# A change to a kernel

A Trainium2 kernel in raw Bass. Each change is traced through the code before it is run; then its result is given, and at the end why.

## The inputs

The reference program's inputs, by name, type and shape:

~~~text
x: float32 [4, 512, 512]
ctx_1024: float32 [4, 512, 256]
L0_xattn_Wq: float32 [512, 512]
L0_xattn_bq: float32 [512]
L0_xattn_Wk: float32 [256, 512]
L0_xattn_bk: float32 [512]
L0_xattn_Wv: float32 [256, 512]
L0_xattn_bv: float32 [512]
L0_xattn_Wkv_dca: float32 [256, 1024]
L0_xattn_bkv_dca: float32 [1024]
L0_xattn_qn_w: float32 [32]
L0_xattn_qn_b: float32 [32]
L0_xattn_kn_w: float32 [32]
L0_xattn_kn_b: float32 [32]
L0_xattn_kn_dca_w: float32 [32]
L0_xattn_kn_dca_b: float32 [32]
L0_xattn_Wo: float32 [512, 512]
L0_xattn_bo: float32 [512]
L0_ffn_Wr: float32 [512, 7]
L0_ffn_br: float32 [7]
L0_ffn_gate_bias: float32 [7]
L0_ffn_Wup: float32 [7, 512, 512]
L0_ffn_bup: float32 [7, 512]
L0_ffn_Wgate: float32 [7, 512, 512]
L0_ffn_bgate: float32 [7, 512]
L0_ffn_Wdown: float32 [7, 512, 512]
L0_ffn_bdown: float32 [7, 512]
L0_ffn_Wsu: float32 [512, 512]
L0_ffn_bsu: float32 [512]
L0_ffn_Wsg: float32 [512, 512]
L0_ffn_bsg: float32 [512]
L0_ffn_Wsd: float32 [512, 512]
L0_ffn_bsd: float32 [512]
~~~

## The kernel

This version passes the check below. Parts that the changes do not touch are left out, as marked.

~~~python
from contextlib import ExitStack
import numpy as np
import concourse.bass as bass
from concourse import mybir
F32 = mybir.dt.float32
F16 = mybir.dt.float16
BF16 = mybir.dt.bfloat16
I32 = mybir.dt.int32
U32 = mybir.dt.uint32
ALU = mybir.AluOpType
ACT = mybir.ActivationFunctionType
AX = mybir.AxisListType
ds = bass.ds
P = 128
B = 4
S = 512
D = 512
C = 256
H = 16
HD = D // H
NDCA = 16
NMAIN = S - NDCA
TB = S // P
NT = B * TB
KD = D // P
KC = C // P
CH = D // P
E = 7
NM = 3
TOP = 2
NBLK = (B * S * TOP + E * (P - 1)) // P
# ... lines 32 to 34 left out
WS = 16.0
# ... lines 36 to 38 left out
VSEG = 5
PAIR = 2
UNROLL = 4
E_EARLY = 2
# ... lines 43 to 48 stand in the diff
    if isinstance(value, int) and value <= 0:
        return
    eng.wait_ge(sem, value)
class Map:
    def __init__(self, nc, base, limit):
        self.nc, self.at, self.limit = nc, base, limit
    def __call__(self, name, shape, dt):
        size = int(np.prod(shape[1:])) * (2 if dt in (F16, BF16) else 4)
# ... lines 57 to 60 left out
def build(nc, t, out, upto=99, dbg=None):
    ctx = ExitStack()
    mine = []
    def sem(name):
        mine.append(nc.alloc_semaphore(name=name))
        return mine[-1]
# ... lines 67 to 72 left out
    with ctx:
# ... lines 74 to 81 left out
        w_exp = nc.alloc_sbuf_tensor_at("w_exp", [P, 2 * E, NM, 2, KD // 2, D], F16, offset=SBUF_LO)
        late_sb = Map(nc, SBUF_LO + 2 * PER_E, SBUF_LO + 3 * PER_E)
        xT_late = late_sb("xT_late", [P, B // 2, KD, 2, S], F16)
# ... lines 85 to 90 left out
        ident = const("ident", [P, P], F32)
        ident_b = const("ident_b", [P, P], BF16)
        ones = const("ones", [P, 2, HD], F32)
# ... lines 94 to 106 left out
        WO_AT = SBUF_HI - CONST - 2 * KD * D * 2
        wo = nc.alloc_sbuf_tensor_at("wo", [P, 2, KD, D], F16, offset=WO_AT)
        V_AT = (WO_AT - V_BYTES) // 32 * 32
        v_all = nc.alloc_sbuf_tensor_at("v_all", [P, VSEG, B * H, HD], F32, offset=V_AT)
        O_AT = V_AT - O_BYTES
        oT_all = nc.alloc_sbuf_tensor_at("oT_all", [P, B, KD, 2, S], F16, offset=O_AT)
        zero = nc.alloc_sbuf_tensor_at("zero", [P, D], F32, offset=O_AT + (B - 1) * KD * 2 * S * 2)
# ... lines 114 to 119 left out
        q_stk = stk_sb("q_stk", [P, SLOTS, S], F16)
        k_stk = stk_sb("k_stk", [P, SLOTS, S], F16)
        A_RAW_AT = stk_sb.at
        a_raw = nc.alloc_sbuf_tensor_at("a_raw", [P, 2, D], F32, offset=A_RAW_AT)
        late_heads = Map(nc, O_AT + (B - 1) * KD * 2 * S * 2 + 2 * S * 2, O_AT + O_BYTES)
        q_hi = late_heads("q_hi", [P, 2, S], F16)
        k_hi = late_heads("k_hi", [P, 2, S], F16)
        nm = nc.alloc_sbuf_tensor_at("nm", [P, TB, HEAD_GROUP, HD], BF16, offset=O_AT - P * TB * 2)
# ... lines 128 to 131 left out
        x0_loaded = sem("x0_loaded")
        bo_loaded = sem("bo_loaded")
# ... lines 134 to 139 stand in the diff
        w_scaled = sem("w_scaled")
        mine.clear()
        def load_half(eng, raw, loaded, k, half, m):
            shared = isinstance(k, int) and k in (0, E + 1)
            src = s_dram[m][:, ds(half * 2, 2), :] if shared else w_dram[m][:, ds((k - 1) * KD + half * 2, 2), :]
            eng.dma_start(raw, src).then_inc(loaded, 16)
        def split_half(pool, raw, loaded, arrived, k, half, m, n, piece):
            x = (k % E if isinstance(k, int) else k) * 2 + half
            hi, lo = (w_exp[:, ds(x, 1), m, y, :, :].rearrange("p o k n -> p (o k n)") for y in range(2))
            w = raw.rearrange("p k n -> p (k n)")
            ws = ws_tile[:, :].broadcast_to([P, KD // 2 * D])
            if piece == 0:
                pool.wait_ge(loaded, 16 * arrived)
                pool.tensor_tensor(hi, w, ws, ALU.mult).then_inc(w_scaled, 1)
            elif piece == 1:
                pool.wait_ge(w_scaled, 2 * n + 1)
                pool.tensor_tensor(seen[:, :], ws_tile[:, :], ws_tile[:, :], ALU.add)
                pool.tensor_scalar(w, w, WS, 0.0, ALU.mult, ALU.add).then_inc(w_scaled, 1)
            else:
                pool.wait_ge(w_scaled, 2 * n + 2)
                pool.tensor_tensor(lo, w, hi, ALU.subtract).then_inc(split_done, 1)
        def scale_half(act, raw, loaded, arrived, k, half, m, n, piece):
            hi = w_exp[:, k % E * 2 + half, m, 0, :, :]
            if piece == 0:
                act.wait_ge(loaded, 16 * arrived)
                act.activation(hi, raw, ACT.Copy, scale=WS).then_inc(w_scaled, 1)
            else:
                act.wait_ge(w_scaled, 2 * n + 1)
                act.activation(raw, raw, ACT.Copy, scale=WS).then_inc(w_scaled, 1)
        plan = dict(locals())
        project(nc, t, sem, plan)
        end_stage()
        if upto > 1:
            attend(nc, t, sem, plan)
# ... lines 174 to 180 left out
def project(nc, t, sem, g_):
    ident, ident_b, ones, v_all, m_main, m_dca, wo = (
        g_[k] for k in ("ident", "ident_b", "ones", "v_all", "m_main", "m_dca", "wo"))
# ... lines 184 to 200 left out
    x_in = sb("x_in", [P, 2, D], F32)
# ... lines 202 to 227 left out
    names = """consts masks sel wq_ld wkv_ld wdca_ld b_loaded a_loaded w_sum b_sum wq_cent w_cent bq_cent b_cent w_16 wq_hi w_hi wq_lo wkv_lo w_lo aff_t aff
        stats aggr veps sd_r rs_r xn_r xT_t cT_t xT_h cT_h xT_l cT_l q_mm k_mm v_mm q_ev k_ev v_ev
        sq_r hv_s hv_r hs_r hr_r qn_r kn_r wo_ld wo_hi wo_16 wo_lo qT_t kT_t qa_r ka_r q_h k_h q_l k_l"""
    s = {n: sem("p_" + n) for n in names.split()}
    x_ld = [sem("p_x_loaded0"), sem("p_x_loaded1")]
    c_ld = [sem("p_c_loaded0"), sem("p_c_loaded1")]
    st_q, st_k = g_["qk_stored"]
    with ExitStack() as ps:
        def bank(name):
            return ps.enter_context(nc.psum_tensor(name, [P, 512], F32))
        psS = ps.enter_context(nc.psum_tensor("p_psS", [P, HEAD_GROUP, 512], F32))
        psX, psC, psQ = (psS[:, n] for n in range(3))
        psK, psV, psQT, psKT = (bank("p_" + n) for n in ("psK", "psV", "psQT", "psKT"))
        block = ps.enter_context(nc.Block())
        def g_of(b, j):
            return b * TB + j
        def load(sp, b, j):
# ... lines 245 to 249 left out
            at_least(sp, s["xn_r"], g - 1)
            sp.dma_start(x_in[:, j % 2], t["x"][b, j * P:(j + 1) * P, :] if isinstance(b, int)
# ... lines 252 to 287 left out
        def _(sp):
# ... lines 289 to 299 left out
            for kv in range(2):
                dst = w_view(bkv[P - NDCA:P, 1, :], True)[:, :, kv, :]
# ... lines 302 to 323 left out
        def _(pool):
# ... lines 325 to 339 left out
            sel = g_["k_stk"][3 * HD:3 * HD + 2, :, :]
# ... lines 341 to 352 left out
            for i in range(2):
# ... lines 354 to 358 left out
                while width:
                    pool.wait_ge(s["b_sum"], 6 * i + k)
                    dst = b_half[:, :, 0:width] if width > 1 else total.unsqueeze(2)
# ... lines 362 to 403 left out
        def _(act):
# ... lines 405 to 431 left out
            def back(b, j):
# ... lines 433 to 435 left out
                for buf, a, p_t, tt, dn, hi, lo, stored, w in (
# ... lines 437 to 442 left out
                    ins = act.activation(a[:, :, 0:m], pt[:, :, 0:m], ACT.Identity,
                                         scale=affine_s[:, w:w + 1], bias=affine_s[:, w + 1:w + 2])
                    if m < P:
                        ins = act.activation(a[:, :, m:P], pt[:, :, m:P], ACT.Identity,
# ... lines 447 to 493 left out
        def _(dve):
# ... lines 495 to 514 left out
                dve.tensor_scalar(ve[:, j % 2], mv[:, j % 2, 1:2], LN_EPS, None, ALU.add).then_inc(s["veps"], 1)
# ... lines 516 to 580 left out
            def early_max(i):
                dve.wait_ge(g_["s_mm"], i + 1)
                psum = psS[:, :, 0:NMAIN], psS[:, :, NMAIN:S]
                nm = g_["nm"][:, i, :, 0:2]
# ... lines 585 to 646 left out
        def _(pe):
            pe.wait_ge(s["masks"], 1)
            def front(b, j):
# ... lines 650 to 652 left out
                for c in range(KD):
                    ins = pe.transpose(psX[:, c * P:(c + 1) * P], xn[:, j % 2, c * P:(c + 1) * P], ident[:, :])
# ... lines 655 to 657 left out
                for c in range(KC):
                    ins = pe.transpose(psC[:, c * P:(c + 1) * P], c_in[:, j % 2, c * P:(c + 1) * P], ident[:, :])
                ins.then_inc(s["cT_t"], 1)
            def product(dst, terms):
                for n, (a, w) in enumerate(terms):
                    ins = pe.matmul(dst, a, w, start=(n == 0), stop=(n == len(terms) - 1))
# ... lines 664 to 666 left out
            def mid(b, j):
# ... lines 668 to 670 left out
                if isinstance(g, int) and g == 0:
                    for c in range(KD):
                        pe.wait_ge(s["wq_lo"], c + 1)
                        for x, y in ((0, 0), (1, 0), (0, 1)):
                            ins = pe.matmul(psQ, xT[:, 0, x, c, :], wq[:, y, c, :], start=(c + x + y == 0), stop=(c == KD - 1 and y == 1))
# ... lines 676 to 682 left out
                for dst, ev, mm, cols in ((psK, "k_ev", "k_mm", slice(0, D)), (psV, "v_ev", "v_mm", slice(D, 2 * D))):
                    at_least(pe, s[ev], g)
                    if j < TB - 1:
                        terms = passes(cT[:, j % 2], wkv, cols, KC)
                    else:
                        terms = passes(cTm, wkv, cols, KC) + passes(cTd, wdca, cols, KC)
                    product(dst[:, :], terms).then_inc(s[mm], 1)
            def back(b, j):
                g = g_of(b, j)
                for src, dst, rdy, used, dn in ((qn, psQT, "qn_r", "qa_r", "qT_t"), (kn, psKT, "kn_r", "ka_r", "kT_t")):
# ... lines 693 to 696 left out
                    for c in range(CH):
                        ins = pe.transpose(dst[:, c * P:(c + 1) * P], src[:, c * P:(c + 1) * P], ident[:, :])
                    ins.then_inc(s[dn], 1)
            def early_scores(i):
# ... lines 701 to 705 left out
                for h in range(HEAD_GROUP):
                    at = slice(h * HD, (h + 1) * HD)
                    ins = pe.matmul(psS[:, h], g_["q_hi"][at, 0, i * P:(i + 1) * P], g_["k_hi"][at, 0, :], start=True, stop=True, tile_position=(h * HD, 0))
                ins.then_inc(g_["s_mm"], 1)
            def steps(b, first, last):
                for j in range(TB):
# ... lines 712 to 715 left out
                    if first and j == 0:
                        pe.wait_ge(s["a_loaded"], 16 * 6)
                        pe.transpose(psKT[:, 0:6], affine[:, :], ident[0:6, 0:6]).then_inc(s["aff_t"], 1)
# ... lines 719 to 729 left out
            back(B - 1, TB - 1)
            for i in range(1, MAX_EARLY):
# ... lines 732 to 739 stand in the diff
    NG = N // G
    RING = (5, 5, 6, 7)
    SUMS = G + 1
    K3 = 3 * HD
    KR = K3 + 2
    PERIODS = NG + 3
    raw = g_["a_raw"]
# ... lines 747 to 752 left out
    names = """m_mm mrow t_mm exp sum_1 sums_mm d_mm v_mm dca_mm d_seen d_rec rec_main rec_dca o_main o_dca o_sum o_hi o_lo"""
    s = {n: sem("a_" + n) for n in names.split()}
    s["s_mm"], s["max"] = g_["s_mm"], g_["seen_max"]
    raw_ld = sem("a_raw_loaded")
    zeroed = sem("a_zeroed")
    CLEAR_AT = 2 * G
    with ExitStack() as ps:
        psS = ps.enter_context(nc.psum_tensor("a_psS", [P, G, 512], F32))
        psT = ps.enter_context(nc.psum_tensor("a_psT", [P, 2, 512], F32))
        psO = ps.enter_context(nc.psum_tensor("a_psO", [P, 512], F32))
        psX = ps.enter_context(nc.psum_tensor("a_psX", [P, 512], F32))
        block = ps.enter_context(nc.Block())
        def scored(p):
            return 0 <= p < NG
        def probs(n, k):
            return p_t[k][:, n % RING[k], :]
        early = [(m, k, half) for m in range(NM) for k in range(E_EARLY) for half in range(2)]
# ... lines 770 to 773 left out
        def _(sp):
            pair = TB // PAIR - 1
            for buf, dst, done, parts in ((g_["q_st"], q_dram, g_["qk_stored"][0], (0, 0, 1)), (g_["k_st"], k_dram, g_["qk_stored"][1], (0, 1, 0))):
# ... lines 777 to 834 left out
                        pool.tensor_tensor(oT_all[:, b, c, 1, :], r_main[:, (p - 3) % 2], oT_all[:, b, c, 0, :], ALU.subtract).then_inc(s["o_lo"], 1)
# ... lines 836 to 882 left out
        def _(dve):
# ... lines 884 to 907 left out
            def scaled_dca(gr):
                dve.wait_ge(s["dca_mm"], gr + 1)
                dve.wait_ge(s["rec_dca"], gr + 1)
                dve.tensor_tensor(r_dca[:, :], psX[:, :], r_dca[:, :], ALU.mult).then_inc(s["o_dca"], 1)
            def scaled_main(gr):
                dve.wait_ge(s["v_mm"], TB * (gr + 1))
                dve.wait_ge(s["rec_main"], gr + 1)
                dve.tensor_tensor(r_main[:, gr % 2], psO[:, :], r_main[:, gr % 2], ALU.mult).then_inc(s["o_main"], 1)
            for p in range(PERIODS):
# ... lines 917 to 925 left out
                if scored(old):
                    inverses(old)
                    scaled_dca(old)
                    main_inverse(old)
# ... lines 930 to 935 stand in the diff
                if i == 0:
                    pe.wait_ge(hi_loaded[p % 2], 32 * (p // 2 + 1))
                at_least(pe, s["max"], TB * p + i)
                for h in range(G):
                    at = slice(h * HD, (h + 1) * HD)
                    ins = pe.matmul(psS[:, h], q_hi[at, p % 2, i * P:(i + 1) * P], k_hi[at, p % 2, :], start=True, stop=True, tile_position=(h * HD, 0))
                ins.then_inc(s["s_mm"], 1)
            def max_rows(gr):
                pe.wait_ge(s["max"], TB * (gr + 1))
                at_least(pe, s["o_dca"], gr - 1)
                for q in range(TB):
                    ins = pe.matmul(psX[:, q * P:(q + 1) * P], nm[:, q, :, :].rearrange("p h o -> p (h o)"), ident_b[:, :], start=True, stop=True)
                ins.then_inc(s["m_mm"], 1)
            def scores_t(w, k):
                if k == 0:
                    pe.wait_ge(loaded[w % SLOTS], 32 * (w // SLOTS + 1))
# ... lines 952 to 955 left out
            def four(dst, stationary, gr, moving, first, last):
                for j in range(G):
                    n = gr * G + j
                    ins = pe.matmul(dst[j * HD:(j + 1) * HD, :], stationary(n), moving(n), start=first, stop=last, tile_position=(0, j * HD))
# ... lines 960 to 982 left out
            for p in range(PERIODS):
# ... lines 984 to 1012 left out
                turned_pair(now, 2, 0)
                if scored(old):
# ... lines 1015 to 1020 stand in the diff
    low = Map(nc, SBUF_LO + E_EARLY * g_["PER_E"], g_["O_AT"])
    xn2 = low("xn2", [P, NT, D], F32)
# ... lines 1023 to 1026 left out
    R = [P, NT, E]
# ... lines 1028 to 1030 left out
    ones = low("ones_r", [P, P], F32)
# ... lines 1032 to 1035 left out
    lg, bg, eq, cand, prod, member, within, tile_n, scan_a, scan_b, place = (
        low("r_" + n, R, F32) for n in "lg bg eq cand prod member within tile_n scan_a scan_b place".split())
    oh = [low(f"oh{k}", R, F32) for k in range(TOP)]
    top = low("top", [P, NT], F32)
    sel = low("sel_l", [P, TOP, NT], F32)
    mx = low("r_mx", [P, NT], F32)
    ex = low("r_ex", [P, TOP, NT], F32)
    den = low("r_den", [P, NT], F32)
# ... lines 1044 to 1063 left out
    x_in = sb("o_x", [P, 3, D], F32)
    x1 = sb("o_x1", [P, 3, D], F32)
# ... lines 1066 to 1068 left out
    st_seen = sb("o_st_seen", [P, 1], F32)
    mv = sb("o_mv", [P, 2, 2], F32)
    ve = sb("o_ve", [P, 2, 1], F32)
# ... lines 1072 to 1081 stand in the diff
    again_ld = [sem(f"o_x1_again_loaded{k}") for k in range(3)]
    y_st = [sem("o_y_stored0"), sem("o_y_stored1")]
    dve_step = sem("o_dve_step")
# ... lines 1085 to 1087 left out
        return x.unsqueeze(1).broadcast_to(R)
    def over_experts(x):
        return x.unsqueeze(2).broadcast_to(R)
    with ExitStack() as ps:
        def bank(name):
            return ps.enter_context(nc.psum_tensor(name, [P, 512], F32))
        psY = [bank("o_psY0"), bank("o_psY1")]
        psN = [bank("o_psN0"), bank("o_psN1")]
        psE = [bank("o_psE0"), bank("o_psE1")]
        psR, psW = bank("o_psR"), bank("o_psW")
        ring = psE + psY + psN
        block = ps.enter_context(nc.Block())
        def nth_chunk(kind, grp, c):
            return KD * ORDER.index((kind, grp)) + c
        def chunk_bank(kind, grp, c):
            return ring[nth_chunk(kind, grp, c) % len(ring)]
        @block.sync
        def _(sp):
            x_rows = t["x"].rearrange("b s d -> (b s) d")
            def load(n):
                at_least(sp, s["x1_r"], n - 2)
                sp.dma_start(x_in[:, n % 3], x_rows[n * P:(n + 1) * P, :]).then_inc(x_ld[n % 3], 16)
            load(1)
            load(2)
            sp.dma_start(wr[:, :, :], t["L0_ffn_Wr"].rearrange("(k p) n -> p k n", p=P)).then_inc(s["r_loaded"], 16)
            sp.dma_start(br[:, :], t["L0_ffn_br"].partition_broadcast(P)).then_inc(s["br_loaded"], 16)
            sp.dma_start(gb[:, :], t["L0_ffn_gate_bias"].partition_broadcast(P)).then_inc(s["br_loaded"], 16)
            sp.dma_start(b_up[:, :], t["L0_ffn_bsu"].rearrange("(c p) -> p c", p=P), allow_slow_non_contiguous=True).then_inc(s["col_loaded"], 16)
            sp.dma_start(b_gate[:, :], t["L0_ffn_bsg"].rearrange("(c p) -> p c", p=P), allow_slow_non_contiguous=True).then_inc(s["col_loaded"], 16)
            for n in range(NT + 1):
                if n < NT:
                    sp.wait_ge(s["x1_r"], n + 1)
                    sp.dma_start(g_["x1_dram"][n * P:(n + 1) * P, :], x1[:, n % 3]).then_inc(x1_st[n % 3], 16)
# ... lines 1121 to 1128 left out
            for b in range(B // 2, B):
                sp.wait_ge(s["xT_l"], TB * (b + 1))
                sp.dma_start(g_["xT_dram"][:, (b - B // 2) * KD * 2 * S:(b - B // 2 + 1) * KD * 2 * S],
                             xT_all[:, b, :, :, :].rearrange("p k x s -> p (k x s)")).then_inc(xT_st[b - B // 2], 16)
            for m in range(NFIRST):
                sp.wait_ge(s["d_r"], m + 1)
# ... lines 1135 to 1139 left out
            for q in xT_st:
                sp.wait_ge(q, 16)
            for q in y_st:
# ... lines 1143 to 1151 stand in the diff
            pool.iota(bidx_i[:, :], pattern=[[1, NBLK]], base=0, channel_multiplier=0).then_inc(s["iota"], 1)
            pool.wait_ge(s["const0"], 1)
            pool.affine_select(out=tri[:, :], in_=tri[:, :], compare_op=ALU.is_ge, fill=0.0, base=-1,
                               pattern=[[1, P]], channel_multiplier=-1).then_inc(s["const1"], 1)
            for n in range(1, NT):
                if n == 1:
                    pool.wait_ge(s["bo_copied"], 1)
                pool.wait_ge(x_ld[n % 3], 16 * (n // 3 + (n % 3 > 0)))
                pool.tensor_tensor(x_in[:, n % 3], x_in[:, n % 3], bo[:, :], ALU.add).then_inc(s["xb_r"], 1)
            pool.wait_ge(g_["xs_zeroed"], 16 * NBLK)
            pool.wait_ge(s["xn_r"], NT)
# ... lines 1163 to 1170 left out
            for landed in scattered:
                pool.wait_ge(landed, 16 * TOP * NT // IN_FLIGHT)
        @block.scalar
        def _(act):
# ... lines 1175 to 1208 left out
            act.wait_ge(s["exp_in"], 1)
            act.activation(ex[:, :, :], sel[:, :, :], ACT.Exp).then_inc(s["exp"], 1)
# ... lines 1211 to 1217 left out
        def _(dve):
            n_links = [0]
            def link(ins):
                n_links[0] += 1
                ins.then_inc(dve_step, 1)
                dve.wait_ge(dve_step, n_links[0])
            def norm(n):
                dve.wait_ge(s["sd_r"], n + 1)
                dve.reciprocal(rs[:, n % 2], sd[:, n % 2]).then_inc(s["rs_r"], 1)
                dve.wait_ge(s["rs_r"], n + 1)
                dve.tensor_scalar(xn2[:, n, :], x1[:, n % 3], mv[:, n % 2, 0:1], rs[:, n % 2],
# ... lines 1229 to 1237 stand in the diff
                dve.tensor_copy(st_seen[:, :], st[:, n % 2, 0:1])
                dve.bn_aggr(mv[:, n % 2], st[:, n % 2]).then_inc(s["aggr"], 1)
                dve.wait_ge(s["aggr"], n + 1)
                dve.tensor_scalar(ve[:, n % 2], mv[:, n % 2, 1:2], LN_EPS, None, ALU.add).then_inc(s["veps"], 1)
            def turned_low(n):
                dve.wait_ge(s["xT_h"], n + 1)
                at = slice(n % TB * P, (n % TB + 1) * P)
                dve.tensor_tensor(xT_all[:, n // TB, :, 1, at], psN[n % 2][:, :].rearrange("p (k n) -> p k n", n=P),
                                  xT_all[:, n // TB, :, 0, at], ALU.subtract).then_inc(s["xT_l"], 1)
            for n in range(NT + 2):
                if n == TB:
# ... lines 1249 to 1251 left out
                    dve.wait_ge(s["bo_copied"], 1)
# ... lines 1253 to 1258 left out
            def up_low(grp, c):
                dve.wait_ge(s["u_h"], KD * grp + c + 1)
                dve.tensor_tensor(uT[grp][:, c, 1, :], u[grp][:, c, :], uT[grp][:, c, 0, :], ALU.subtract).then_inc(s["u_l"], 1)
            def gated(grp, c):
                dve.wait_ge(s["silu"], KD * grp + c + 1)
                dve.tensor_tensor(g[:, c, :], g[:, c, :], u[grp][:, c, :], ALU.mult).then_inc(s["g_r"], 1)
            def gated_low(grp, c):
                dve.wait_ge(s["g_h"], KD * grp + c + 1)
                dve.tensor_tensor(gT[grp][:, c, 1, :], g[:, c, :], gT[grp][:, c, 0, :], ALU.subtract).then_inc(s["g_l"], 1)
            def down(grp, j):
                m = TB * grp + j
                dve.wait_ge(s["d_mm"], m + 1)
                dve.wait_ge(again_ld[m % 3], 16 * (m // 3 + 1))
                at_least(dve, y_st[m % 2], 16 * (m // 2))
                dve.scalar_tensor_tensor(y[:, m % 2], chunk_bank("d", grp, j)[:, :], 1.0 / WS, x1_again[:, m % 3], ALU.mult, ALU.add).then_inc(s["d_r"], 1)
            def choose(k):
# ... lines 1275 to 1277 left out
                link(dve.tensor_reduce(top[:, :], cand[:, :, :], AX.X, ALU.max))
                link(dve.tensor_tensor(oh[k][:, :, :], cand[:, :, :], over_experts(top[:, :]), ALU.is_equal))
                if k == 0:
                    link(dve.scalar_tensor_tensor(bg[:, :, :], oh[0][:, :, :], -3.0e38, bg[:, :, :], ALU.mult, ALU.add))
            up_low(0, 0)
            dve.wait_ge(s["r_mm"], NT)
            dve.wait_ge(s["br_loaded"], 32)
            link(dve.tensor_copy(logits[:, :, :], psR[:, 0:NT * (E + 1)].rearrange("p (n e) -> p n e", e=E + 1)[:, :, 0:E]))
            link(dve.tensor_tensor(lg[:, :, :], logits[:, :, :], over_tiles(br[:, :]), ALU.add))
            link(dve.tensor_tensor(bg[:, :, :], lg[:, :, :], over_tiles(gb[:, :]), ALU.add))
            choose(0)
            up_low(0, 1)
# ... lines 1290 to 1306 stand in the diff
            src, dst = tile_n, scan_a
            step = 1
            while step < NT:
                link(dve.tensor_copy(dst[:, 0:step, :], src[:, 0:step, :]))
                link(dve.tensor_tensor(dst[:, step:NT, :], src[:, step:NT, :], src[:, 0:NT - step, :], ALU.add))
                src, dst = dst, (scan_b if dst is scan_a else scan_a)
# ... lines 1313 to 1326 left out
            link(dve.tensor_tensor(base[:, :], cum[:, :], nblk[:, :], ALU.subtract))
            link(dve.tensor_tensor(place[:, :, :], within[:, :, :], incl[:, :, :], ALU.add))
            link(dve.tensor_tensor(place[:, :, :], place[:, :, :], tile_n[:, :, :], ALU.subtract))
            link(dve.scalar_tensor_tensor(place[:, :, :], over_tiles(base[:, :]), float(P), place[:, :, :], ALU.mult, ALU.add))
            for k in range(TOP):
# ... lines 1332 to 1337 stand in the diff
                if c:
                    gated_low(0, c - 1)
# ... lines 1340 to 1342 left out
            link(dve.tensor_reduce(blk_f[:, :], cmpb[:, :, :], AX.X, ALU.add))
            link(dve.tensor_scalar(blk_f[:, :], blk_f[:, :], 1.0, None, ALU.add))
            link(dve.tensor_scalar(wrap[:, :], blk_f[:, :], float(E), None, ALU.is_ge))
            link(dve.scalar_tensor_tensor(wrap[:, :], wrap[:, :], -float(E), blk_f[:, :], ALU.mult, ALU.add))
# ... lines 1347 to 1371 left out
        def _(pe):
            def turn(n):
# ... lines 1374 to 1376 left out
                for c in range(KD):
                    ins = pe.transpose(psN[n % 2][:, c * P:(c + 1) * P], xn2[:, n, c * P:(c + 1) * P], ident[:, :])
                ins.then_inc(s["nT_t"], 1)
            def attended(n):
                b, j = divmod(n, TB)
                at_least(pe, s["x1_r"], n - 1)
                terms = [(q, x, y) for q in range(KD) for x, y in ((0, 0), (1, 0), (0, 1))]
                for i, (q, x, y) in enumerate(terms):
                    ins = pe.matmul(psY[n % 2][:, :], oT_all[:, b, q, x, j * P:(j + 1) * P], wo[:, y, q, :],
                                    start=(i == 0), stop=(i == len(terms) - 1))
                ins.then_inc(s["y_mm"], 1)
            def scores(n):
# ... lines 1389 to 1391 left out
                for q in range(KD):
                    ins = pe.matmul(psR[:, n * (E + 1):n * (E + 1) + E], nT[:, q, :], wr[:, q, :], start=(q == 0), stop=(q == KD - 1))
# ... lines 1394 to 1407 left out
            def product(dst, terms):
                for i, (a, b) in enumerate(terms):
                    ins = pe.matmul(dst[:, :], a, b, start=(i == 0), stop=(i == len(terms) - 1))
                return ins
            def up(grp, c):
                free("u", grp, c)
                pe.wait_ge(s["xT_l"], TB * grp + TB)
                at = slice(c * P, (c + 1) * P)
                product(chunk_bank("u", grp, c), [(weight(0, y, q)[:, at], xT_all[:, grp, q, x, :]) for q in range(KD)
                                                  for x, y in ((0, 0), (1, 0), (0, 1))]).then_inc(s["u_mm"], 1)
            def gate(grp, c):
                free("g", grp, c)
                pe.wait_ge(s["u_l"], KD * grp + KD)
                at = slice(c * P, (c + 1) * P)
                product(chunk_bank("g", grp, c), [(weight(1, y, q)[:, at], uT[grp][:, q, x, :]) for q in range(KD)
                                                  for x, y in ((0, 0), (1, 0), (0, 1))]).then_inc(s["g_mm"], 1)
            def down(grp, j):
                free("d", grp, j)
                pe.wait_ge(s["g_l"], KD * grp + KD)
                at = slice(j * P, (j + 1) * P)
                product(chunk_bank("d", grp, j), [(gT[grp][:, q, x, at], weight(2, y, q)) for q in range(KD)
                                                  for x, y in ((0, 0), (1, 0), (0, 1))]).then_inc(s["d_mm"], 1)
            def prefix():
                pe.wait_ge(s["const1"], 2)
                pe.wait_ge(s["member"], 1)
                m = member[:, :, :].rearrange("p n e -> p (n e)")
# ... lines 1434 to 1443 stand in the diff
            up(0, 0)
            scores(NT - 2)
            turn(NT - 1)
            up(0, 1)
# ... lines 1448 to 1456 stand in the diff
                gate(1, c)
            for j in range(TB):
# ... lines 1459 to 1461 left out
def routed(nc, t, sem, g_):
    w_exp, blk_k, blk_w, ident, seen, ws_tile, bias = (
        g_[k] for k in "w_exp blk_k blk_w ident seen ws_tile bias".split())
    tag = "e_"
    N = NBLK
    sb = Map(nc, SBUF_LO + E * g_["PER_E"], g_["AUX_AT"])
    x_in = sb(tag + "x", [P, 2, D], F32)
# ... lines 1469 to 1474 left out
    raw = sb("e_raw", [P, 2, 2, D], F32)
    names = "xT_t xT_h xT_l u_mm u_r uT_t uT_h uT_l g_mm g_in silu g_r gT_t gT_h gT_l y_mm y_r b_up b_gate"
    s = {n: sem(tag + n) for n in names.split()}
    x_ld = [sem(tag + "x_loaded0"), sem(tag + "x_loaded1")]
    raw_ld = [sem("e_raw_loaded0"), sem("e_raw_loaded1")]
    late_ld = sem("e_late_loaded")
# ... lines 1481 to 1483 left out
    def run(eng, step):
        peeled = 4
        left = (N - 2 - peeled) % UNROLL
        for n in range(peeled):
            step(n, n % 2, n // 2)
        if N - 2 - peeled >= UNROLL:
            with eng.Fori(0, (N - 2 - peeled) // UNROLL) as r:
                for q in range(UNROLL):
                    step(r * UNROLL + peeled + q, q % 2, r * (UNROLL // 2) + (peeled + q) // 2)
        for n in range(N - 2 - left, N - 2):
            step(n, n % 2, n // 2)
        for n in range(N - 2, N + 2):
            step(n, n % 2, n // 2)
    with ExitStack() as ps:
        def bank(name):
            return ps.enter_context(nc.psum_tensor(tag + name, [P, 512], F32))
        psX, psU, psUT, psG, psGT, psY = (bank(n) for n in ("psX", "psU", "psUT", "psG", "psGT", "psY"))
        block = ps.enter_context(nc.Block())
        @block.sync
        def _(sp):
            def rows(name, n):
                return g_[name][ds(n * P, P), :]
            def load(n, j):
                at_least(sp, s["xT_t"], n - 1)
                sp.dma_start(x_in[:, j], rows("xs_dram", n)).then_inc(x_ld[j], 16)
            def biases(n):
                k = sp.value_load(blk_k[0:1, ds(n, 1)], min_val=1, max_val=E)
                for m, (name, done, used) in enumerate((("L0_ffn_bup", "b_up", "u_r"), ("L0_ffn_bgate", "b_gate", "g_in"))):
                    at_least(sp, s[used], n)
                    sp.dma_start(bias[:, m, :], t[name][ds(k - 1, 1), :].rearrange("o n -> (o n)").partition_broadcast(P)).then_inc(s[done], 16)
            def step(n, j, i):
                if not isinstance(n, int) or n + 2 < N:
# ... lines 1516 to 1521 left out
                if isinstance(n, int) and n == N - 2:
                    sp.wait_ge(s["y_mm"], 2 * (B * S // P))
                    sp.dma_start(g_["xT_late"][:, :, :, :, :].rearrange("p b k x s -> p (b k x s)"), g_["xT_dram"]).then_inc(late_ld, 16)
                    sp.dma_start(g_["of_first"][:, :, :], g_["x1_dram"][0:NBASE * P, :].rearrange("(n p) d -> p n d", p=P)).then_inc(late_ld, 16)
# ... lines 1526 to 1610 left out
                    dve.tensor_tensor(g[:, :], g[:, :], u[:, j], ALU.mult).then_inc(s["g_r"], 1)
# ... lines 1612 to 1614 left out
        def _(pe):
            def transposes(dst, src, done):
                for c in range(KD):
                    ins = pe.transpose(dst[:, c * P:(c + 1) * P], src[:, c * P:(c + 1) * P], ident[:, :])
                ins.then_inc(done, 1)
            def product(dst, a, w, m, chunks=range(KD)):
                terms = []
# ... lines 1622 to 1624 left out
                for k, (stationary, moving) in enumerate(terms):
                    ins = pe.matmul(dst[:, :], stationary, moving, start=(k == 0 and chunks[0] == 0),
# ... lines 1627 to 1632 left out
            def step(n, j, i):
# ... lines 1634 to 1644 left out
                if live(n, 1):
                    pe.wait_ge(s["g_r"], n)
                    at_least(pe, s["gT_l"], n - 1)
                    transposes(psGT, g, s["gT_t"])
                if live(n, 0):
                    pe.wait_ge(s["u_r"], n + 1)
                    at_least(pe, s["uT_l"], n)
                    transposes(psUT, u[:, j], s["uT_t"])
                if live(n, 2):
                    product(psY, gT[:, j], w2, 2, range(KD // 2, KD)).then_inc(s["y_mm"], 1)
                if live(n, -1):
                    pe.wait_ge(x_ld[(j + 1) % 2], (i + 1 if j == 0 else i + 2) * 16)
                    at_least(pe, s["xT_l"], n + 1)
                    transposes(psX, x_in[:, (j + 1) % 2], s["xT_t"])
                if live(n, 0):
                    pe.wait_ge(s["uT_l"], n + 1)
                    at_least(pe, s["g_in"], n)
# ... lines 1662 to 1667 stand in the diff
    GRP = (NT - NFIRST) // TB
    K3 = 3 * (E + 1)
    low = Map(nc, SBUF_LO, SBUF_LO + g_["PER_E"])
    yr0 = low("l_yr0", [P, 6, TOP, D], F32)
    sb = Map(nc, g_["LATE_AT"], g_["WO_AT"] + 2 * KD * D * 2)
    yr1 = sb("l_yr1", [P, NT - 6, TOP, D], F32)
# ... lines 1674 to 1679 left out
    bd_16 = sb("bd_16", [K3, D], F32)
    bd_hi = sb("bd_hi", [K3, D], F16)
# ... lines 1682 to 1690 stand in the diff
    def yr(m, k):
        return yr0[:, m, k, :] if m < 6 else yr1[:, m - 6, k, :]
    def row(m):
        return of[:, m, :] if m < NBASE else of_more[:, m - NBASE, :]
    with ExitStack() as ps:
        def bank(name):
            return ps.enter_context(nc.psum_tensor("l_" + name, [P, 512], F32))
        ring = [bank(f"ps{k}") for k in range(6)]
        psP = [bank("psP0"), bank("psP1")]
        block = ps.enter_context(nc.Block())
        def nth_chunk(kind, grp, c):
            return KD * ORDER.index((kind, grp)) + c
        def chunk_bank(kind, grp, c):
            return ring[nth_chunk(kind, grp, c) % len(ring)]
# ... lines 1705 to 1707 left out
        def _(sp):
# ... lines 1709 to 1712 left out
            def store(m):
                if m < NFIRST:
                    sp.wait_ge(s["p_r"], m + 1)
                else:
                    sp.wait_ge(s["d_r"], m - NFIRST + 1)
# ... lines 1718 to 1784 left out
        def _(dve):
            def up_low(grp, c):
                dve.wait_ge(s["u_h"], KD * grp + c + 1)
                dve.tensor_tensor(uT[:, grp, c, 1, :], u[:, grp, c, :], uT[:, grp, c, 0, :], ALU.subtract).then_inc(s["u_l"], 1)
            def gated(grp, c):
                dve.wait_ge(s["silu"], KD * grp + c + 1)
                dve.tensor_tensor(g[:, c, :], g[:, c, :], u[:, grp, c, :], ALU.mult).then_inc(s["g_r"], 1)
            def gated_low(grp, c):
                dve.wait_ge(s["g_h"], KD * grp + c + 1)
                dve.tensor_tensor(gT[:, grp, c, 1, :], g[:, c, :], gT[:, grp, c, 0, :], ALU.subtract).then_inc(s["g_l"], 1)
# ... lines 1795 to 1840 left out
        def _(pe):
# ... lines 1842 to 1848 left out
            def product(dst, terms):
                for i, (a, b) in enumerate(terms):
                    ins = pe.matmul(dst[:, :], a, b, start=(i == 0), stop=(i == len(terms) - 1))
# ... lines 1852 to 1857 left out
            def gate(grp, c):
                free("g", grp, c)
                pe.wait_ge(s["u_l"], KD * grp + KD)
                at = slice(c * P, (c + 1) * P)
                product(chunk_bank("g", grp, c), [(weight(1, y, q)[:, at], uT[:, grp, q, x, :]) for q in range(KD)
                                                  for x, y in ((0, 0), (1, 0), (0, 1))]).then_inc(s["g_mm"], 1)
            def down(grp, j):
                free("d", grp, j)
                pe.wait_ge(s["g_l"], KD * grp + KD)
                at = slice(j * P, (j + 1) * P)
                product(chunk_bank("d", grp, j), [(pT[:, NFIRST + TB * grp + j, :], bd[:, :])] + [
                    (gT[:, grp, q, x, at], weight(2, y, q)) for q in range(KD)
                    for x, y in ((0, 0), (1, 0), (0, 1))]).then_inc(s["d_mm"], 1)
            def turn_probs(q):
                at_least(pe, s["pT_c"], q - 1)
                for c in range(4):
                    ins = pe.transpose(psP[q % 2][0:K3, c * P:(c + 1) * P], pmat[:, 4 * q + c, :, :].rearrange("p a e -> p (a e)"), ident[:, :])
                ins.then_inc(s["pT_t"], 1)
            def first_bias(m):
                if m == 0:
                    pe.wait_ge(s["pT_c"], NT // 4)
                    pe.wait_ge(s["bd1"], 1)
# ... lines 1880 to 1886 stand in the diff
            up(1, 0)
            up(1, 1)
# ... lines 1889 to 1917 left out
~~~

## The check

Each version is built for the chip and then run in the instruction-level simulator with its race detector on. The run must end, and the outputs must be finite and agree with the reference within bounds. A version can fail by a data race, a semaphore race, a deadlock, NaN or inf, wrong values, a read of memory that it has not written, or a refusal by the build. The simulator fills memory that was never written with NaN and refuses most reads of bytes that still belong to an earlier tile.

## Change 1, to the kernel above

~~~diff
--- before.py
+++ after.py
@@ -43,6 +43,8 @@
 HEAD_GROUP = 4
 SLOTS = HEAD_GROUP
 MAX_EARLY = 2
+UP_EARLY = 2
+Y_EARLY = 2
 IN_FLIGHT = 4
 SBUF_LO, SBUF_HI = 16512, 229344
 def at_least(eng, sem, value):
@@ -134,6 +136,8 @@
         stk_loaded = [sem(f"stack_loaded{n}") for n in range(SLOTS)]
         hi_loaded = [sem(f"hi_loaded{n}") for n in range(2)]
         s_mm = sem("a_s_mm")
+        late_u_mm = sem("l_u_mm")
+        y_mm = sem("o_y_mm")
         seen_max = sem("a_max")
         xs_zeroed = sem("xs_zeroed")
         split_done = sem("w_split_done")
@@ -732,8 +736,8 @@
                 early_scores(i)
 SCALE = float(HD) ** -0.5
 def attend(nc, t, sem, g_):
-    ident, ident_b, ones, v_all, oT_all, q_stk, k_stk, q_hi, k_hi, nm, zero, loaded, hi_loaded = (
-        g_[k] for k in "ident ident_b ones v_all oT_all q_stk k_stk q_hi k_hi nm zero stk_loaded hi_loaded".split())
+    ident, ident_b, ones, v_all, oT_all, wo, q_stk, k_stk, q_hi, k_hi, nm, zero, loaded, hi_loaded = (
+        g_[k] for k in "ident ident_b ones v_all oT_all wo q_stk k_stk q_hi k_hi nm zero stk_loaded hi_loaded".split())
     q_dram, k_dram = g_["q_dram"], g_["k_dram"]
     N = B * H
     G = HEAD_GROUP
@@ -930,6 +934,9 @@
                     scaled_main(old)
                 if scored(p + 1):
                     maxima(p + 1, 0)
+            dve.wait_ge(g_["x0_loaded"], 16)
+            dve.wait_ge(g_["bo_loaded"], 16)
+            dve.tensor_tensor(raw[:, 0, :], raw[:, 0, :], raw[:, 1, :], ALU.add)
         @block.tensor
         def _(pe):
             def scores(p, i):
@@ -1015,6 +1022,14 @@
                     values(old, 3)
                 turned_pair(now, 2, 1)
                 turned_pair(now, 3, 0)
+            pe.wait_ge(s["max"], TB * NG)
+            pe.wait_ge(s["o_lo"], KD)
+            for n in range(Y_EARLY):
+                terms = [(q, x, y) for q in range(KD) for x, y in ((0, 0), (1, 0), (0, 1))]
+                for i, (q, x, y) in enumerate(terms):
+                    ins = pe.matmul(psS[:, n], oT_all[:, 0, q, x, n * P:(n + 1) * P], wo[:, y, q, :],
+                                    start=(i == 0), stop=(i == len(terms) - 1))
+                ins.then_inc(g_["y_mm"], 1)
 def output(nc, t, sem, g_):
     w_exp, ident, oT_all, wo, slot, prob, pmat, blk_k, blk_w, b_up, b_gate = (
         g_[k] for k in "w_exp ident oT_all wo slot prob pmat blk_k blk_w b_up b_gate".split())
@@ -1072,10 +1087,11 @@
     sd = sb("o_sd", [P, 2, 1], F32)
     rs = sb("o_rs", [P, 2, 1], F32)
     sqrt_first = sb("sqrt_first", [P, 1], F32)
-    names = """r_loaded bo_copied br_loaded col_loaded xb_r y_mm x1_r stats aggr veps sd_r rs_r xn_r nT_t nT_c r_mm logit
+    names = """r_loaded bo_copied br_loaded col_loaded xb_r x1_r stats aggr veps sd_r rs_r xn_r nT_t nT_c r_mm logit
         xT_h xT_l u_mm u_r u_h u_l g_mm silu g_r g_h g_l d_mm d_r
         const0 const1 iota member prefix exp_in exp slots probs"""
     s = {n: sem("o_" + n) for n in names.split()}
+    s["y_mm"] = g_["y_mm"]
     x_ld = [sem(f"o_x_loaded{k}") for k in range(3)]
     x1_st = [sem(f"o_x1_stored{k}") for k in range(3)]
     xT_st = [sem("o_xT_stored0"), sem("o_xT_stored1")]
@@ -1143,9 +1159,6 @@
                 sp.wait_ge(q, 8 * NFIRST)
         @block.gpsimd
         def _(pool):
-            pool.wait_ge(g_["x0_loaded"], 16)
-            pool.wait_ge(g_["bo_loaded"], 16)
-            pool.tensor_tensor(x_in[:, 0], g_["a_raw"][:, 0, :], g_["a_raw"][:, 1, :], ALU.add).then_inc(s["xb_r"], 1)
             pool.memset(tri[:, :], 1.0).then_inc(s["const0"], 1)
             pool.memset(ones[:, :], 1.0).then_inc(s["const1"], 1)
             pool.iota(ramp_i[:, :], pattern=[[-1, E]], base=E, channel_multiplier=0).then_inc(s["iota"], 1)
@@ -1229,9 +1242,10 @@
                                   ALU.subtract, ALU.mult).then_inc(s["xn_r"], 1)
             def residual(n):
                 dve.wait_ge(s["y_mm"], n + 1)
-                dve.wait_ge(s["xb_r"], n + 1)
+                at_least(dve, s["xb_r"], n)
                 at_least(dve, x1_st[n % 3], 16 * (n // 3))
-                dve.scalar_tensor_tensor(x1[:, n % 3], psY[n % 2][:, :], 1.0 / WS, x_in[:, n % 3], ALU.mult, ALU.add).then_inc(s["x1_r"], 1)
+                dve.scalar_tensor_tensor(x1[:, n % 3], psY[n % 2][:, :], 1.0 / WS, x_in[:, n % 3] if n else g_["a_raw"][:, 0, :],
+                                         ALU.mult, ALU.add).then_inc(s["x1_r"], 1)
                 dve.wait_ge(s["x1_r"], n + 1)
                 dve.bn_stats(st[:, n % 2], x1[:, n % 3]).then_inc(s["stats"], 1)
                 dve.wait_ge(s["stats"], n + 1)
@@ -1290,17 +1304,7 @@
             choose(1)
             dve.tensor_tensor(member[:, :, :], oh[0][:, :, :], oh[1][:, :, :], ALU.add).then_inc(s["member"], 1)
             up_low(0, 2)
-            for k in range(TOP):
-                link(dve.tensor_tensor(prod[:, :, :], lg[:, :, :], oh[k][:, :, :], ALU.mult))
-                link(dve.tensor_reduce(sel[:, k, :], prod[:, :, :], AX.X, ALU.add))
-            link(dve.tensor_tensor(mx[:, :], sel[:, 0, :], sel[:, 1, :], ALU.max))
-            for k in range(TOP):
-                link(dve.tensor_tensor(sel[:, k, :], sel[:, k, :], mx[:, :], ALU.subtract))
-            dve.tensor_copy(den[:, :], mx[:, :]).then_inc(s["exp_in"], 1)
             up_low(0, 3)
-            up_low(1, 0)
-            up_low(1, 1)
-            up_low(1, 2)
             dve.wait_ge(s["prefix"], 1)
             link(dve.tensor_copy(within[:, :, :], psW[:, 0:NT * E].rearrange("p (n e) -> p n e", e=E)))
             link(dve.tensor_copy(tile_n[:, :, :], psW[:, NT * E:2 * NT * E].rearrange("p (n e) -> p n e", e=E)))
@@ -1332,6 +1336,16 @@
                 link(dve.tensor_tensor(prod[:, :, :], place[:, :, :], oh[k][:, :, :], ALU.mult))
                 link(dve.tensor_reduce(slot_f[:, k, :], prod[:, :, :], AX.X, ALU.add))
             dve.tensor_copy(slot[:, :, :], slot_f[:, :, :]).then_inc(s["slots"], 1)
+            up_low(1, 0)
+            for k in range(TOP):
+                link(dve.tensor_tensor(prod[:, :, :], lg[:, :, :], oh[k][:, :, :], ALU.mult))
+                link(dve.tensor_reduce(sel[:, k, :], prod[:, :, :], AX.X, ALU.add))
+            link(dve.tensor_tensor(mx[:, :], sel[:, 0, :], sel[:, 1, :], ALU.max))
+            for k in range(TOP):
+                link(dve.tensor_tensor(sel[:, k, :], sel[:, k, :], mx[:, :], ALU.subtract))
+            dve.tensor_copy(den[:, :], mx[:, :]).then_inc(s["exp_in"], 1)
+            up_low(1, 1)
+            up_low(1, 2)
             up_low(1, 3)
             for c in range(KD):
                 gated(0, c)
@@ -1434,10 +1448,9 @@
                 pe.matmul(psW[:, 0:NT * E], tri[:, :], m, start=True, stop=True)
                 pe.matmul(psW[:, NT * E:2 * NT * E], ones[:, :], m, start=True, stop=True).then_inc(s["prefix"], 1)
             for n in range(NT):
-                if n >= 2:
+                if n >= Y_EARLY:
                     turn(n - 2)
-                attended(n)
-                if n >= 2:
+                    attended(n)
                     scores(n - 2)
             turn(NT - 2)
             pe.wait_ge(g_["split_done"], 2 * NM * E_EARLY + 1)
@@ -1448,9 +1461,9 @@
             scores(NT - 1)
             up(0, 2)
             up(0, 3)
+            prefix()
             for c in range(KD):
                 up(1, c)
-            prefix()
             for c in range(KD):
                 gate(0, c)
             for c in range(KD):
@@ -1662,6 +1675,16 @@
                     product(psG, uT, w, 1).then_inc(s["g_mm"], 1)
             step(-1, 1, -1)
             run(pe, step)
+            pe.wait_ge(late_ld, 32)
+            pe.wait_ge(g_["split_done"], (E + 1) * (2 * NM) + 2 * NM + 1)
+            pe.wait_ge(s["xT_l"], N)
+            pe.wait_ge(s["u_r"], N)
+            for c, dst in enumerate((psX, psU)[:UP_EARLY]):
+                terms = [(q, x, y) for q in range(KD) for x, y in ((0, 0), (1, 0), (0, 1))]
+                for i, (q, x, y) in enumerate(terms):
+                    ins = pe.matmul(dst[:, :], w_exp[:, 2 + q // 2, 0, y, q % 2, c * P:(c + 1) * P], g_["xT_late"][:, 0, q, x, :],
+                                    start=(i == 0), stop=(i == len(terms) - 1))
+                ins.then_inc(g_["late_u_mm"], 1)
 def late(nc, t, sem, g_, out):
     w_exp, slot, prob, pmat, ident, xT, of, b_up, b_gate = (
         g_[k] for k in "w_exp slot prob pmat ident xT_late of_first b_up b_gate".split())
@@ -1682,9 +1705,10 @@
     bd = sb("bd", [P, D], F16)
     low3 = sb("low3", [K3, 1], F32)
     pT = sb("pT", [P, NT, P], F16)
-    names = """u_mm u_r u_h u_l g_mm silu g_r g_h g_l d_mm d_r
+    names = """u_r u_h u_l g_mm silu g_r g_h g_l d_mm d_r
         d_loaded low3 zero3 bd0 bd1 pT_t pT_c acc0 acc1 p_mm p_r stored"""
     s = {n: sem("l_" + n) for n in names.split()}
+    s["u_mm"] = g_["late_u_mm"]
     ready = [sem(f"l_gathered{m}") for m in range(NT // 2)]
     base_ld = [sem(f"l_base_loaded{q}") for q in range(NT // NBASE - 1)]
     ORDER = (("u", 0), ("u", 1), ("g", 0), ("g", 1), ("d", 0), ("d", 1))
@@ -1880,7 +1904,7 @@
                 at_least(pe, s["p_r"], m - 1)
                 pe.matmul(psP[m % 2][:, :], pT[:, m, :], bd[:, :], start=True, stop=True).then_inc(s["p_mm"], 1)
             pe.wait_ge(g_["split_done"], (E + 1) * (2 * NM) + 2 * NM + 1)
-            for c in range(KD):
+            for c in range(UP_EARLY, KD):
                 up(0, c)
             turn_probs(0)
             turn_probs(1)
~~~

### Trace

1. The hunks in order.
 - Constants `UP_EARLY = 2`, `Y_EARLY = 2`.
 - New semaphores `late_u_mm`, `y_mm`, allocated before `mine.clear()`.
 - `attend` fetches `wo`.
 - DVE tail of `attend`: `raw[:, 0] += raw[:, 1]`.
 - PE tail of `attend`: two output-projection tiles into `psS[:, 0]` and `psS[:, 1]`.
 - `output` takes `y_mm` from the plan.
 - Pool loses the x0+bo add and its two waits.
 - `residual` waits `xb_r` at n and reads `a_raw[:, 0]` for n=0.
 - DVE routing moved: slots first, `exp_in` after `up_low(1, 0)`.
 - PE `output`: `attended` only for n>=2, and `prefix()` before `up(1, c)`.
 - PE tail of `routed`: two up chunks into `psX`, `psU`.
 - `late`: `u_mm` from the plan, `up(0, c)` from c=2.

2. Semaphore lifetime. Both new names precede `mine.clear()`, as do `s_mm` and `seen_max`, which serve two stages. `y_mm` counts 1, 2 in `attend`, then 3..16 in `output`, all from PE. `late_u_mm` counts 1, 2 in `routed`, then 3 upward in `late`, PE again. One engine increments each, in order, so no wait can be met by a different source.

3. Which banks do the early tiles use? `attend` allocates `a_psS` first, four banks, so `psS[:, 0]` and `psS[:, 1]` are the first two. `output` allocates `o_psY0`, `o_psY1` first: the same two. Its next writer of bank 0 is `attended(2)`, behind `at_least(pe, s["x1_r"], 1)`; bank 1 is next written by `attended(3)`, behind 2. The banks match.

4. Are those banks free in `attend`? `pe.wait_ge(s["max"], TB * NG)` is 4*16 = 64. `scores(p, i)` itself waits `TB * p + i`, so the last tile (p=15, i=3) waits 63 and its maximum gives 64. The maxima readers of `psS` are finished at 64. The printed write of the max rows goes to `psX`, and `scaled_main` reads the values from `psO`. The destination of `scores_t` is left out; a separate `psT` exists for it.

5. Operands of the early tiles. A head group is 4*32 = 128 columns, so one group fills one chunk c of `oT_all`, and batch 0 is groups 0..3. `o_lo` rises once per group, after a subtraction that reads the high half; `o_lo >= KD` = 4 covers both halves of all four chunks. Rows n*128..n*128+127 with n=0,1 are in batch 0. `wo` is written in `project` (`wo_hi`, `wo_lo`) and kept at `WO_AT`, with the stage end between. The term list equals `attended`: (0,0), (1,0), (0,1) for q=0..3, start at i=0 and stop at i=11. The product is the same.

6. Output count on PE: old n=0,1 did only `attended`. New n=0,1 do nothing; n=2 does turn(0), attended(2), scores(0), as before. `residual(0)` needs `y_mm` 1 and `residual(1)` needs 2, both already posted. Total is 2+14 = 16 = NT.

7. The x0+bo move. Pool now gives `xb_r` only for n=1..15, n at index n; the wait `at_least(dve, s["xb_r"], n)` gives 0 (skipped), 1, ..., 15. This agrees. The load into `x_in[:, 0]` for n=3 waits `x1_r` 1 and cannot meet a pool write of tile 0 any more. The DVE waits `x0_loaded` and `bo_loaded` before adding. `output`'s opening SP lines load only 1 and 2, so x0 is loaded earlier; the issuing lines are left out.

8. Can something clobber `a_raw[:, 0]` before `residual(0)`? Formerly pool read it first, then ran its memsets; now those memsets and iota can run before the DVE read. If `tri` or `ones_r` lay on it there would be a race. The stack's base and most `low` entries are left out. The DVE's later writes follow `residual(0)` in order, with a `bo_copied` wait from tile TB. ACT writes derived from `nT_t` depend on `xn_r`, hence on tile 0. `raw[:, 1]` is only read, so the `bo` copy sees the same bytes. No printed line shows an overlap.

9. DVE in-place add: same shape fp32 in SBUF, both inputs in the same partitions, legal. It has no increment, and its reader is the same engine one stage later. The Trainium skill says DRAIN alone does not make a same-engine read-after-write safe (VectorE: DVE Perf Modes). Here a stage end separates them. The lines between the two stages are left out; other cross-stage data, such as `wo` and `v_all`, rests on a stage end too.

10. Routing move. `prod`, `lg`, `oh`, `sel`, `mx` are DVE buffers in `link` chains. The slot block overwrites `prod` but leaves `lg` and `oh` in the printed lines; the moved block rewrites `prod` before reading it. `place`, `within`, `tile_n` are disjoint from `sel`. `exp_in` follows linked writes of both `sel` rows. Data is right.

11. Does the new order cycle? PE: up(0,0..3), `prefix()` waits `member`; DVE reaches `member` after `up_low(0, 0)`, `up_low(0, 1)` and `r_mm` 16, all issued on PE before `prefix`. DVE then waits `prefix`, with nothing of `up(1, c)` before it. `up_low(1, 0)` needs `u_h` 5, which needs `up(1, 0)`, after `prefix` on PE: available. ACT remains: it waits `exp_in` somewhere. If that wait preceded the fifth `u_h`, ACT and DVE would block each other. Its position among the evictions is left out, so this stays the open risk. `up(1, 2)` needs bank reuse through ACT evictions, with no extra DVE need visible.

12. Tail of `routed`. N = (4096+889)//128 = 38. SP issues the two late loads after `y_mm` 32, which PE reaches before 38; each adds 16, so 32 is exact. `xT_l` 38 and `u_r` 38 finish the readers of `psX` and `psU`. `split_done` 55 = 9 rounds * 6 + 1 is the same number `late` awaited; the raw buffer `e_raw` and its load semaphores belong to `routed`, so the count is completed there. No wait points to a later stage.

13. Operands there. Shared expert k=8 gives 8%7=1, halves 2 and 3: `2 + q // 2`, `q % 2` fit. `xT_late[:, 0]` is group 0. `routed` allocates `psX`, `psU` first; `late` ring starts at `ps0`, `ps1`, so chunks 0 and 1 match. `late` continues at c=2 with `u_mm` 3, 4.

14. Weighing. Counts, banks and operands agree everywhere printed. The riskiest new access is the cross-stage read of `psS[:, 0]` as `psY[0]`, closed by `dve.wait_ge(s["y_mm"], n + 1)` and equal bank order. The remaining risks are the hidden position of ACT's `exp_in` wait and the placement of `a_raw`. The forecast is a pass.

Verdict before the run: it passes the check (chance of passing: 72 in 100).

### Result

The version read memory that it had not written, or went out of bounds.

~~~text
RuntimeError: Attempt to read data for psum tensor o_psY0 (id: 10) accessed memory that's potentially conflicting with
  - a_psS (line 764, 
~~~

## Trying a fix

The message, cut after `line 764, `, says that a read through `o_psY0` met bytes still owned by `a_psS`. The new tail of `attend` accumulates output tiles 0 and 1 into `psS[:, 0]` and `psS[:, 1]`, that is `a_psS`. With `attended` now skipped for n=0, `residual(0)` reads `psY[0]`, a new tensor at that address that nothing has written. Step 3 matched banks; ownership goes by tensor, and no semaphore count changes it.

The same slip follows twice: tile 1 through `o_psY1`, and the tail of `routed`, which fills `psX` and `psU` for `late` to read as `ring[0]` and `ring[1]`. The repair must give writer and reader one tensor. A four-bank tensor held in `build` serves every stage at unchanged bank positions and stays allocated, whereas keeping `a_psS` would read a released tensor.

~~~diff
--- before.py
+++ after.py
@@ -171,4 +171,5 @@
                 act.wait_ge(w_scaled, 2 * n + 1)
                 act.activation(raw, raw, ACT.Copy, scale=WS).then_inc(w_scaled, 1)
+        psS = ctx.enter_context(nc.psum_tensor("psS", [P, HEAD_GROUP, 512], F32))
         plan = dict(locals())
         project(nc, t, sem, plan)
@@ -240,5 +241,5 @@
         def bank(name):
             return ps.enter_context(nc.psum_tensor(name, [P, 512], F32))
-        psS = ps.enter_context(nc.psum_tensor("p_psS", [P, HEAD_GROUP, 512], F32))
+        psS = g_["psS"]
         psX, psC, psQ = (psS[:, n] for n in range(3))
         psK, psV, psQT, psKT = (bank("p_" + n) for n in ("psK", "psV", "psQT", "psKT"))
@@ -762,5 +763,5 @@
     CLEAR_AT = 2 * G
     with ExitStack() as ps:
-        psS = ps.enter_context(nc.psum_tensor("a_psS", [P, G, 512], F32))
+        psS = g_["psS"]
         psT = ps.enter_context(nc.psum_tensor("a_psT", [P, 2, 512], F32))
         psO = ps.enter_context(nc.psum_tensor("a_psO", [P, 512], F32))
@@ -1108,6 +1109,6 @@
         def bank(name):
             return ps.enter_context(nc.psum_tensor(name, [P, 512], F32))
-        psY = [bank("o_psY0"), bank("o_psY1")]
-        psN = [bank("o_psN0"), bank("o_psN1")]
+        psY = [g_["psS"][:, n] for n in range(2)]
+        psN = [g_["psS"][:, n] for n in range(2, 4)]
         psE = [bank("o_psE0"), bank("o_psE1")]
         psR, psW = bank("o_psR"), bank("o_psW")
@@ -1511,5 +1512,6 @@
         def bank(name):
             return ps.enter_context(nc.psum_tensor(tag + name, [P, 512], F32))
-        psX, psU, psUT, psG, psGT, psY = (bank(n) for n in ("psX", "psU", "psUT", "psG", "psGT", "psY"))
+        psX, psU, psUT, psG = (g_["psS"][:, n] for n in range(4))
+        psGT, psY = bank("psGT"), bank("psY")
         block = ps.enter_context(nc.Block())
         @block.sync
@@ -1720,5 +1722,5 @@
         def bank(name):
             return ps.enter_context(nc.psum_tensor("l_" + name, [P, 512], F32))
-        ring = [bank(f"ps{k}") for k in range(6)]
+        ring = [g_["psS"][:, k] for k in range(4)] + [bank("ps4"), bank("ps5")]
         psP = [bank("psP0"), bank("psP1")]
         block = ps.enter_context(nc.Block())
~~~

Early products and their readers now name one tensor in both handovers, so the ownership refusal should go. The four shared banks plus at most four stage banks still fill the eight banks of PSUM exactly. Slices such as `psS[:, n]` already serve as banks in `project`. The left-out lines may use a bank in a way a slice does not support, and ACT's hidden `exp_in` wait or the placement of `a_raw` may hide a second fault; a pass is likelier. Chance of passing: 77 in 100.

The patched version passed the check.

The run confirms the shared tensor for both hand-overs; no hunk was tested alone, and the patched version was not run on a chip. Instructions, waits and bank positions stay as they were, so the patch settles ownership without changing what the program does, and gives up nothing of the change. It only satisfies the check; it mends no fault that a chip would be shown to meet. The forecast's "still fill the eight banks of PSUM exactly" fails for `routed`: four shared banks and two of its own make six.

## Why change 1 failed

The rule is the check's own: most reads of bytes that still belong to an earlier tile are refused, whatever the order, and this read through `o_psY0` was. Before the change `attended(0)` and `attended(1)` wrote `psY` inside `output`, and `up(0, 0)` and `up(0, 1)` wrote `ring` inside `late`, so each reader's tensor had its own writer.

A chip is likely unharmed: the Trainium skill's page on PSUM says that nothing resets its data within a process.

The trace in hindsight. Step 3 compared addresses: "`output` allocates `o_psY0`, `o_psY1` first: the same two ... The banks match." It took equal banks to make a value readable under a new tensor's name, which the check's last sentence rules out. Step 14 named this the riskiest access, then closed it by a semaphore wait and "equal bank order", neither of which passes ownership.

Step 13 repeated the slip: "`late` ring starts at `ps0`, `ps1`, so chunks 0 and 1 match". The failing run stopped before that hand-over, which would likely have been refused as well; the patched version mends it too. The counts of steps 4, 6, 7 and 12 (64, 16, 38 and 55 among them) recount correctly. The open risks of steps 8 and 11, the placement of `a_raw` and ACT's `exp_in` wait, did not show as faults when the patched version ran to the end.

To carry over. When a change moves a write into an earlier stage and leaves the read in a later one, check that both use the same tensor, not merely the same bytes or bank, or that the reader's own tensor is written before it is read; a semaphore orders write and read but does not pass ownership in this check.
